# A change to a kernel

A Trainium2 kernel in Tile. Each change is traced through the code before it is run; then its result is given, and at the end why.

## The inputs

From the reference program:

~~~python
kernel_name = 'mk_seq_preln_d1_jaxref_r8_549cf1'
_drawn_inputs = setup_inputs
def setup_inputs(seed: int=0):
    np.random.seed(seed)
    _w = jnp.asarray
    def _L0_attn_setup():
        import jax, jax.numpy as jnp
        import numpy as np
        EPS = 1e-05
        HEADS = 16
        DIM_HEAD = 64
        SCALE = DIM_HEAD ** (-0.5)
        def _layernorm(x, g, b):
            mu = jnp.mean(x, axis=-1, keepdims=True)
            var = jnp.var(x, axis=-1, keepdims=True)
            return (x - mu) * jax.lax.rsqrt(var + EPS) * g + b
        key = jax.random.key(seed)
        ks = jax.random.split(key, 4)
        b, n, dim = (2, 256, 128)
        inner = HEADS * DIM_HEAD
        x = jax.random.normal(ks[0], (b, n, dim), dtype=jnp.float32)
        Wq = jax.random.normal(ks[1], (dim, inner), dtype=jnp.float32) * dim ** (-0.5)
        Wkv = jax.random.normal(ks[2], (dim, 2 * DIM_HEAD), dtype=jnp.float32) * dim ** (-0.5)
        Wo = jax.random.normal(ks[3], (inner, dim), dtype=jnp.float32) * inner ** (-0.5)
        return {'x': x, 'ln1_g': jnp.ones((dim,), jnp.float32), 'ln1_b': jnp.zeros((dim,), jnp.float32), 'Wq': Wq, 'Wkv': Wkv, 'Wo': Wo, 'ln2_g': jnp.ones((dim,), jnp.float32), 'ln2_b': jnp.zeros((dim,), jnp.float32)}
    _L0_attn_in = _L0_attn_setup()
    def _L0_ffn_setup():
        import jax, jax.numpy as jnp
        import numpy as np
        H = 128
        F = 512
        E = 8
        TOP_K = 2
        B, S = (1, 256)
        key = jax.random.key(seed)
        k0, k1, k2, k3 = jax.random.split(key, 4)
        hidden_states = jax.random.normal(k0, (B, S, H), dtype=jnp.float32)
        gate_w = jax.random.normal(k1, (E, H), dtype=jnp.float32) * 0.02
        gate_up_w = jax.random.normal(k2, (E, 2 * F, H), dtype=jnp.float32) * 0.02
        down_w = jax.random.normal(k3, (E, H, F), dtype=jnp.float32) * 0.02
        return {'hidden_states': hidden_states, 'gate_w': gate_w, 'gate_up_w': gate_up_w, 'down_w': down_w}
    _L0_ffn_in = _L0_ffn_setup()
    _d = {'L0_attn_x': _L0_attn_in['x'], 'L0_attn_ln1_g': _L0_attn_in['ln1_g'], 'L0_attn_ln1_b': _L0_attn_in['ln1_b'], 'L0_attn_Wq': _L0_attn_in['Wq'], 'L0_attn_Wkv': _L0_attn_in['Wkv'], 'L0_attn_Wo': _L0_attn_in['Wo'], 'L0_attn_ln2_g': _L0_attn_in['ln2_g'], 'L0_attn_ln2_b': _L0_attn_in['ln2_b'], 'L0_ffn_gate_w': _L0_ffn_in['gate_w'], 'L0_ffn_gate_up_w': _L0_ffn_in['gate_up_w'], 'L0_ffn_down_w': _L0_ffn_in['down_w']}
    _x0 = _d['L0_attn_x']
    _d['L0_attn_x'] = jax.random.normal(jax.random.fold_in(jax.random.key(seed), 1), (4, 512, 128), dtype=_x0.dtype)
    del _x0
    return _d
def setup_inputs(seed=0):
    import zlib
    import numpy as np
    out = dict(_drawn_inputs(seed))
    spreads = {'L0_attn_ln1_g': (1.0, 0.2),
     'L0_attn_ln1_b': (0.0, 0.1),
     'L0_attn_ln2_g': (1.0, 0.2),
     'L0_attn_ln2_b': (0.0, 0.1)}
    factors = {'L0_ffn_gate_w': 8.0, 'L0_ffn_gate_up_w': 8.0, 'L0_ffn_down_w': 8.0}
    for name, (base, spread) in spreads.items():
        noise = np.random.default_rng([zlib.crc32(name.encode()), seed]).standard_normal(out[name].shape)
        drawn = base * np.exp(spread * noise) if base else spread * noise
        out[name] = jnp.asarray(drawn.astype(out[name].dtype))
    for name, factor in factors.items():
        out[name] = (out[name] * factor).astype(out[name].dtype)
    return out
~~~

## The kernel

This version passes the check below.

~~~python
import math
from contextlib import ExitStack
import concourse.bass as bass
import concourse.tile as tile
from concourse import mybir
from concourse.masks import make_identity
from concourse._compat import with_exitstack
F32 = mybir.dt.float32
I32 = mybir.dt.int32
U32 = mybir.dt.uint32
AF = mybir.ActivationFunctionType
ALU = mybir.AluOpType
AX = mybir.AxisListType
EPS = 1e-05
HEADS = 16
DH = 64
SCALE = DH ** (-0.5)
TURN = 5
PE, REST = True, False
TOP_K = 2
WIDE = 128
ROW = 144
NONE = 8192
@with_exitstack
def tile_attention_then_moe(
    ctx: ExitStack,
    tc: tile.TileContext,
    x: bass.AP,
    g1: bass.AP,
    b1: bass.AP,
    wq: bass.AP,
    wkv: bass.AP,
    wo: bass.AP,
    g2: bass.AP,
    b2: bass.AP,
    gate_t: bass.AP,
    gu_t: bass.AP,
    down_t: bass.AP,
    out: bass.AP,
):
    nc = tc.nc
    P = 128
    B, S, D = x.shape
    NT = S // P
    NP = HEADS // 2
    E, F2 = gu_t.shape[1:]
    F = F2 // 2
    NF = F // P
    const = ctx.enter_context(tc.tile_pool(name="const", bufs=1))
    p2 = ctx.enter_context(tc.tile_pool(name="p2", bufs=2))
    p1 = ctx.enter_context(tc.tile_pool(name="p1", bufs=1))
    once = ctx.enter_context(tc.tile_pool(name="once", bufs=1))
    p6 = ctx.enter_context(tc.tile_pool(name="p6", bufs=7))
    p4 = ctx.enter_context(tc.tile_pool(name="p4", bufs=4))
    p9 = ctx.enter_context(tc.tile_pool(name="p9", bufs=9))
    p11 = ctx.enter_context(tc.tile_pool(name="p11", bufs=11))
    p3 = ctx.enter_context(tc.tile_pool(name="p3", bufs=3))
    small = ctx.enter_context(tc.tile_pool(name="small", bufs=4))
    ps_sc = ctx.enter_context(tc.tile_pool(name="ps_sc", bufs=2, space=bass.MemoryType.PSUM))
    ps_tp = ctx.enter_context(tc.tile_pool(name="ps_tp", bufs=3, space=bass.MemoryType.PSUM))
    ps_av = ctx.enter_context(tc.tile_pool(name="ps_av", bufs=1, space=bass.MemoryType.PSUM))
    N = B * S
    FULL = [
        max(0, ((b + 1) * S * TOP_K - E * (WIDE - 1) + WIDE - 1) // WIDE) for b in range(B - 1)
    ]
    STARTS = [0] + FULL
    TILES = STARTS[-1] + (N * TOP_K - STARTS[-1] * WIDE + E * (WIDE - 1)) // WIDE
    STARTS.append(TILES)
    spare = E * N
    dram = ctx.enter_context(tc.tile_pool(name="dram", bufs=1, space=bass.MemoryType.DRAM))
    slots = dram.tile([E * N + 2 * P, ROW], F32, tag="slots", name="slots")
    parts = dram.tile([TOP_K * N, D], F32, tag="parts", name="parts")
    xs = []
    for b in range(B):
        xb = const.tile([P, NT, D], F32, tag=f"x{b}", name=f"x{b}")
        nc.sync.dma_start(xb, x[b].rearrange("(p c) d -> p c d", p=P))
        xs.append(xb)
    g1_sb = const.tile([P, 1], F32, tag="g1", name="g1_sb")
    b1_sb = const.tile([P, 1], F32, tag="b1", name="b1_sb")
    nc.scalar.dma_start(g1_sb, g1.rearrange("(p o) -> p o", o=1))
    nc.scalar.dma_start(b1_sb, b1.rearrange("(p o) -> p o", o=1))
    wkk = const.tile([P, 2, DH], F32, tag="wkk", name="wkk")
    wv = const.tile([P, DH], F32, tag="wv", name="wv")
    for j in range(2):
        nc.scalar.dma_start(wkk[:, j, :], wkv[:, 0:DH])
    nc.scalar.dma_start(wv, wkv[:, DH : 2 * DH])
    wq_sb = const.tile([P, NP, P], F32, tag="wq", name="wq_sb")
    nc.scalar.dma_start(wq_sb, wq.rearrange("d (c i) -> d c i", i=P))
    wo_sb = const.tile([P, NP, D], F32, tag="wo", name="wo_sb")
    nc.sync.dma_start(wo_sb, wo.rearrange("(c p) d -> p c d", p=P))
    g2_sb = const.tile([P, D], F32, tag="g2", name="g2_sb")
    b2_sb = const.tile([P, D], F32, tag="b2", name="b2_sb")
    nc.sync.dma_start(g2_sb, g2.partition_broadcast(P))
    nc.sync.dma_start(b2_sb, b2.partition_broadcast(P))
    gate_sb = const.tile([P, E], F32, tag="gate", name="gate_sb")
    nc.sync.dma_start(gate_sb, gate_t)
    ident = const.tile([P, P], F32, tag="ident", name="ident")
    make_identity(nc, ident)
    neg_half = const.tile([P, NT], F32, tag="neg_half", name="neg_half")
    nc.gpsimd.memset(neg_half, -0.5)
    euler = const.tile([P, NT], F32, tag="euler", name="euler")
    nc.gpsimd.memset(euler, math.e)
    rank = const.tile([P, NT, E], F32, tag="rank", name="rank")
    for e in range(E):
        nc.gpsimd.memset(rank[:, :, e : e + 1], float(E - e))
    below = const.tile([P, 2, P], F32, tag="below", name="below")
    nc.gpsimd.memset(below, 1.0)
    nc.gpsimd.affine_select(
        below[:, 0, :], below[:, 0, :], [[1, P]], ALU.is_gt, 0.0, base=0, channel_multiplier=-1
    )
    def numbers(what, shape, pattern, base=0, channel=0):
        t = const.tile(shape, F32, tag=what, name=what)
        nc.gpsimd.iota(
            t, pattern, base=base, channel_multiplier=channel, allow_small_or_imprecise_dtypes=True
        )
        return t
    token = numbers("token", [P, B, NT], [[TOP_K * S, B], [1, NT]], base=-NONE, channel=TOP_K * NT)
    first = numbers("first", [P, E], [[N, E]])
    expert = numbers("expert", [P, E], [[1, E]])
    tile_no = numbers("tile_no", [P, TILES], [[1, TILES]])
    tile_at = numbers("tile_at", [P, TILES], [[WIDE, TILES]], base=-spare)
    full = numbers("full", [P, N // WIDE + 1], [[WIDE, N // WIDE + 1]])
    upto = const.tile([P, E, E], F32, tag="upto", name="upto")
    nc.gpsimd.memset(upto, 1.0)
    nc.gpsimd.affine_select(
        upto, upto, [[1, E], [-1, E]], ALU.is_ge, 0.0, base=0, channel_multiplier=0
    )
    some = const.tile([P, NT + 1, E], F32, tag="some", name="some")
    nc.gpsimd.memset(some, 0.0)
    free = const.tile([P, E], F32, tag="free", name="free")
    nc.gpsimd.tensor_copy(free, first)
    taken = const.tile([P, E], F32, tag="taken", name="taken")
    nc.gpsimd.tensor_copy(taken, first)
    gap = const.tile([1, 1], F32, tag="gap", name="gap")
    PER = 10
    assert WIDE <= 2 * P and (E * N + 2 * P) % (PER * P) == 0
    blank = p2.tile([P, PER, ROW], F32, tag="exT", name="blank")
    nc.gpsimd.memset(blank, 0.0)
    for g in range(0, (E * N + 2 * P) // P, PER):
        nc.sync.dma_start(
            slots[g * P : (g + PER) * P, :].rearrange("(g p) d -> p g d", p=P), blank
        )
    def moments(src, tag, twice=False, st=None):
        n = src.shape[1]
        if st is None:
            st = small.tile([P, n, 6], F32, tag="st", name=f"st_{tag}")
            for c in range(n):
                nc.vector.bn_stats(st[:, c, :], src[:, c, :])
            yield
        mv = small.tile([P, n, 2], F32, tag="mv", name=f"mv_{tag}")
        for c in range(n):
            nc.vector.bn_aggr(mv[:, c, :], st[:, c, :])
        ve = small.tile([P, n], F32, tag="ve", name=f"ve_{tag}")
        if twice:
            nc.vector.tensor_scalar(ve, mv[:, :, 1], 1.0 + EPS, EPS * EPS, ALU.mult, ALU.add)
        else:
            nc.vector.tensor_scalar_add(ve, mv[:, :, 1], EPS)
        rstd = small.tile([P, n], F32, tag="rstd", name=f"rstd_{tag}")
        nc.gpsimd.tensor_tensor(rstd, ve, neg_half[:, 0:n], ALU.pow)
        return mv, rstd
    def normalize(dst, src, tag, twice=False):
        mv, rstd = yield from moments(src, tag, twice)
        n = src.shape[1]
        less = small.tile([P, n], F32, tag="less", name=f"less_{tag}")
        nc.gpsimd.tensor_tensor(less, mv[:, :, 0], rstd, ALU.mult)
        nc.gpsimd.tensor_scalar_mul(less, less, -1.0)
        yield
        for c in range(n):
            nc.scalar.activation(
                dst[:, c, :], src[:, c, :], AF.Identity, bias=less[:, c : c + 1],
                scale=rstd[:, c : c + 1],
            )
    def pause(n):
        for _ in range(n):
            yield
    def apart(others, scatter):
        for other in others + (read if others is filled else []):
            tc.declare_no_dep(scatter.ins, other.ins, reason="each token's rows are its own")
        others.append(scatter)
        nc.gpsimd.memset(gap, 0.0)
    def follow(ins, scatters):
        for scatter in scatters:
            tc.add_manual_dep(
                ins.ins, scatter.ins.name,
                mybir.DependencyInfo(mybir.DependencyClass.Sync, mybir.DependencyReason.DATA),
                reason="reads what was scattered",
            )
    def project(b):
        xn = p2.tile([P, NT, D], F32, tag="ln", name=f"xn_{b}")
        yield from normalize(xn, xs[b], f"a{b}", twice=True)
        yield PE
        tp = ps_tp.tile([P, NT, P], F32, tag="tp", name=f"tp_x_{b}")
        for c in range(NT):
            nc.tensor.transpose(tp[:, c, :], xn[:, c, :], ident)
        xnT = p1.tile([P, NT, P], F32, tag="xnT", name=f"xnT_{b}")
        nc.vector.tensor_scalar(xnT, tp, g1_sb, b1_sb, ALU.mult, ALU.add)
        xnT_flat = xnT.rearrange("p c t -> p (c t)")
        yield PE
        kp = ps_tp.tile([P, S], F32, tag="tp", name=f"kp_{b}")
        nc.tensor.matmul(kp, wkk.rearrange("p j d -> p (j d)"), xnT_flat, start=True, stop=True)
        kT = p2.tile([P, S], F32, tag="kT", name=f"kT_{b}")
        nc.vector.tensor_copy(kT, kp)
        v = p2.tile([P, NT, DH], F32, tag="v", name=f"v_{b}")
        qT = []
        if b > 0:
            yield PE
        for c in range(NP):
            qp = ps_tp.tile([P, S], F32, tag="tp", name=f"qp_{b}_{c}")
            nc.tensor.matmul(qp, wq_sb[:, c, :], xnT_flat, start=True, stop=True)
            qT.append(p9.tile([P, S], F32, tag="qT", name=f"qT_{b}_{c}"))
            nc.scalar.mul(qT[c], qp, SCALE)
            qkv[b] = qT, kT, v
            yield PE
            if c == 0:
                vp = ps_tp.tile([P, NT, DH], F32, tag="tp", name=f"vp_{b}")
                for t in range(NT):
                    nc.tensor.matmul(vp[:, t, :], xnT[:, t, :], wv, start=True, stop=True)
                nc.vector.tensor_copy(v, vp)
                yield PE
    def scores(b, p, t):
        qT, kT, _ = qkv[b]
        sc = ps_sc.tile([P, 2, S], F32, tag="sc", name=f"sc_{b}_{p}_{t}")
        for j in range(2):
            half = slice(j * DH, (j + 1) * DH)
            nc.tensor.matmul(
                sc[:, j, :], qT[p][half, t * P : (t + 1) * P], kT[half, :], start=True, stop=True
            )
        return sc
    def largest(b, p, t, sc):
        nmax = small.tile([P, 2], F32, tag="nmax", bufs=6, name=f"nmax_{b}_{p}_{t}")
        nc.vector.tensor_reduce(nmax, sc, AX.X, ALU.max, negate=True)
        return sc, nmax
    def weigh(b, p, t, sc, nmax):
        ex = p6.tile([P, 2, S], F32, tag="ex", name=f"ex_{b}_{p}_{t}")
        den = small.tile([P, 2], F32, tag="den", bufs=6, name=f"den_{b}_{p}_{t}")
        for j in range(2):
            nc.scalar.activation(
                ex[:, j, :], sc[:, j, :], AF.Exp, bias=nmax[:, j : j + 1],
                accum_out=den[:, j : j + 1],
            )
        return ex, den
    def divide(b, p, t, ex, den):
        rden = small.tile([P, 2], F32, tag="rden", bufs=6, name=f"rden_{b}_{p}_{t}")
        nc.vector.reciprocal(rden, den)
        nc.gpsimd.tensor_scalar_mul(ex[:, 0, :], ex[:, 0, :], rden[:, 0:1])
        nc.vector.tensor_scalar_mul(ex[:, 1, :], ex[:, 1, :], rden[:, 1:2])
    def turn(b, p, t, ex, exT):
        copies = []
        for j in range(2):
            tp = ps_tp.tile([P, NT, P], F32, tag="tp", name=f"tp_{b}_{p}_{t}_{j}")
            for c in range(NT):
                nc.tensor.transpose(tp[:, c, :], ex[:, j, c * P : (c + 1) * P], ident)
            copies.append((exT[:, j, :, t * P : (t + 1) * P], tp))
        return copies
    def values(b, p, exT, oT):
        v = qkv[b][2]
        av = ps_av.tile([P, S], F32, tag="av", name=f"av_{b}_{p}")
        for c in range(NT):
            for j in range(2):
                nc.tensor.matmul(
                    av[j * DH : (j + 1) * DH, :], v[:, c, :], exT[:, j, c, :],
                    start=(c == 0), stop=(c == NT - 1),
                )
            if c < NT - 1:
                yield
        oT[p] = p11.tile([P, S], F32, tag="oT", name=f"oT_{b}_{p}")
        nc.scalar.copy(oT[p], av)
        if p == NP - 1:
            others.append([output(b, oT), PE])
        yield
    def output(b, oT):
        late = b == B - 1
        y = p2.tile([P, NT, D], F32, tag="y", name=f"y_at_{b}")
        if late:
            st = small.tile([P, NT, 6], F32, tag="st", name=f"st_c{b}")
        nc.gpsimd.tensor_tensor(
            xs[b], xs[b], b2_sb.unsqueeze(1).to_broadcast([P, NT, D]), ALU.add
        )
        for t in range(NT):
            yp = ps_tp.tile([P, D], F32, tag="tp", name=f"yp_{b}_{t}")
            for c in range(NP):
                nc.tensor.matmul(
                    yp, oT[c][:, t * P : (t + 1) * P], wo_sb[:, c, :],
                    start=(c == 0), stop=(c == NP - 1),
                )
            nc.scalar.copy(y[:, t, :], yp)
            if late and t > 0:
                nc.vector.bn_stats(st[:, t - 1, :], y[:, t - 1, :])
            yield PE if t < NT - 1 else REST
        if late:
            nc.vector.bn_stats(st[:, NT - 1, :], y[:, NT - 1, :])
            yield from pause(1)
            yield from between_late(b, y, st)
        else:
            yield from between(b, y)
        yield from route(b, *hs.pop(b))
    def advance(queue, on_pe=None):
        for row in list(queue):
            while on_pe is None or row[1] == on_pe:
                try:
                    row[1] = next(row[0]) or REST
                except StopIteration:
                    queue.remove(row)
                    break
                return
    def attention():
        steps = [
            (b, p, t) for b in range(B) for p in range(NP) for t in range(NT)
        ]
        end = len(steps)
        held, exTs, oTs, rows, aheads = {}, {}, {}, [], []
        tiles = experts()
        aheads.append([project(0), REST])
        while 0 not in qkv:
            advance(aheads)
        def score(i):
            held[i] = largest(*steps[i], scores(*steps[i]))
        def softmax(i):
            held[i] = weigh(*steps[i], *held[i])
        def pieces(on_pe):
            advance(others, on_pe if i < end else None)
            advance(aheads, on_pe)
        for i in range(0, end + TURN, 2):
            if 0 < i <= end:
                divide(*steps[i - 1], *held[i - 1])
            if i % (NP * NT) == 10 and steps[i][0] + 1 < B:
                b = steps[i][0] + 1
                aheads.append([project(b), REST])
            if i < end:
                score(i)
                score(i + 1)
            else:
                next(tiles)
            pieces(True)
            if i < NP:
                advance(aheads, True)
            for s in (i - TURN, i - TURN + 1):
                copies = []
                if 0 <= s < end:
                    b, p, t = steps[s]
                    if t == 0:
                        exTs[b, p] = p2.tile([P, 2, NT, S], F32, tag="exT", name=f"exT_{b}_{p}")
                    copies = turn(b, p, t, held.pop(s)[0], exTs[b, p])
                    nc.scalar.copy(*copies[0])
                    if s == i - TURN:
                        nc.vector.tensor_copy(*copies[1])
                    if t == NT - 1:
                        oT = oTs.setdefault(b, [None] * NP)
                        rows.append([values(b, p, exTs.pop((b, p)), oT), REST])
                if i < end:
                    softmax(s + TURN)
                if s > i - TURN and copies:
                    nc.scalar.copy(*copies[1])
            pieces(False)
            if i >= end:
                next(tiles)
            advance(rows)
            advance(rows)
            if i < end:
                divide(*steps[i], *held[i])
            pieces(False)
            if i in (end - 4, end - 2):
                next(tiles)
        while rows:
            advance(rows)
        for _ in tiles:
            advance(others)
    def between(g, y):
        yn = p2.tile([P, NT, D], F32, tag="ln2", name=f"yn_{g}")
        yield from normalize(yn, y, f"c{g}")
        yield
        nc.gpsimd.tensor_tensor(yn, yn, g2_sb.unsqueeze(1).to_broadcast([P, NT, D]), ALU.mult)
        yield
        nc.gpsimd.tensor_tensor(xs[g], xs[g], yn, ALU.add)
        yield
        hn = p2.tile([P, NT, ROW], F32, tag="hn", name=f"hn_{g}")
        yield from normalize(hn[:, :, 0:D], xs[g], f"d{g}")
        yield PE
        hs[g] = hn, turned(g, hn)
        yield PE
    def between_late(g, y, st):
        mv, rstd = yield from moments(y, f"c{g}", st=st)
        yield
        xg = xs[g]
        yn = p2.tile([P, NT, D], F32, tag="ln2", name=f"yn_{g}")
        for c in range(NT):
            nc.vector.scalar_tensor_tensor(
                yn[:, c, :], y[:, c, :], mv[:, c, 0:1], g2_sb, ALU.subtract, ALU.mult
            )
        yield
        yield from pause(1)
        for c in range(NT):
            nc.vector.scalar_tensor_tensor(
                xg[:, c, :], yn[:, c, :], rstd[:, c : c + 1], xg[:, c, :], ALU.mult, ALU.add
            )
        yield
        hn = p2.tile([P, NT, ROW], F32, tag="hn", name=f"hn_{g}")
        mv, rstd = yield from moments(xg, f"d{g}")
        yield from pause(2)
        for c in range(NT):
            nc.vector.tensor_scalar(
                hn[:, c, 0:D], xg[:, c, :], mv[:, c, 0:1], rstd[:, c : c + 1],
                ALU.subtract, ALU.mult,
            )
        yield from pause(1)
        yield PE
        hs[g] = hn, turned(g, hn)
        yield from pause(1)
        yield PE
    def turned(g, hn):
        tp = ps_tp.tile([P, NT, P], F32, tag="tp", name=f"tp_h_{g}")
        for c in range(NT):
            nc.tensor.transpose(tp[:, c, :], hn[:, c, 0:D], ident)
        hT = p1.tile([P, NT, P], F32, tag="hT", name=f"hT_{g}")
        nc.vector.tensor_copy(hT, tp)
        return hT
    def route(g, hn, hT):
        n = NT
        late = g == B - 1
        def t1(what):
            return small.tile([P, n], F32, tag=what, name=f"{what}_{g}")
        def t8(what):
            return small.tile([P, n, E], F32, tag=what, name=f"{what}_{g}")
        def wide(a):
            return a.unsqueeze(2).to_broadcast([P, n, E])
        hits = small.tile([P, TOP_K, n, E], F32, tag="hits", bufs=2, name=f"hits_{g}")
        def first_largest(a, m, what, hit):
            eq, r = t8("eq_" + what), t1("r_" + what)
            nc.vector.tensor_tensor(eq, a, wide(m), ALU.is_equal)
            nc.vector.tensor_tensor(eq, eq, rank[:, 0:n, :], ALU.mult)
            nc.vector.tensor_reduce(r, eq, AX.X, ALU.max)
            nc.vector.tensor_tensor(hit, eq, wide(r), ALU.is_equal)
        lp = ps_tp.tile([P, n, E], F32, tag="tp", name=f"lp_{g}")
        for c in range(n):
            nc.tensor.matmul(lp[:, c, :], hT[:, c, :], gate_sb, start=True, stop=True)
        yield
        lmax, lg = t1("lmax"), t8("lg")
        nc.vector.tensor_reduce(lmax, lp, AX.X, ALU.max)
        nc.vector.tensor_tensor(lg, lp, wide(lmax), ALU.subtract)
        first_largest(lp, lmax, "a", hits[:, 0])
        yield
        rest, second = t8("rest"), t1("second")
        nc.vector.scalar_tensor_tensor(rest, hits[:, 0], -3e38, lg, ALU.mult, ALU.add)
        nc.vector.tensor_reduce(second, rest, AX.X, ALU.max)
        power = t1("power")
        nc.gpsimd.tensor_tensor(power, euler, second, ALU.pow)
        first_largest(rest, second, "b", hits[:, 1])
        yield
        top = t8("top")
        nc.vector.tensor_tensor(top, hits[:, 0], hits[:, 1], ALU.add)
        for c in range(n):
            nc.vector.tensor_tensor(some[:, c + 1], some[:, c], top[:, c], ALU.add)
        yield
        weight = small.tile([P, TOP_K, n], F32, tag="weight", name=f"weight_{g}")
        both = t1("both")
        nc.vector.tensor_scalar_add(both, power, 1.0)
        nc.vector.reciprocal(weight[:, 0], both)
        nc.vector.tensor_tensor(weight[:, 1], weight[:, 0], power, ALU.mult)
        won = small.tile([P, TOP_K, n, E], F32, tag="won", bufs=2, name=f"won_{g}")
        for k in range(TOP_K):
            nc.vector.tensor_tensor(won[:, k], hits[:, k], wide(weight[:, k]), ALU.mult)
        nc.vector.tensor_tensor(hn[:, :, D : D + E], won[:, 0], won[:, 1], ALU.add)
        row = t8("row")
        nc.vector.tensor_tensor(row, top, wide(token[:, g, :]), ALU.mult)
        nc.vector.scalar_tensor_tensor(
            hn[:, :, D + E :], hits[:, 1], float(NT), row, ALU.mult, ALU.add
        )
        if late:
            yield from pause(1)
        yield PE
        cp = ps_tp.tile([P, 2, E], F32, tag="tp", name=f"cp_{g}")
        for i in range(2):
            nc.tensor.matmul(cp[:, i], below[:, i, :], some[:, n], start=True, stop=True)
        yield
        base, at = small.tile([P, E], F32, tag="base", name=f"base_{g}"), t8("at")
        nc.vector.tensor_tensor(base, free, cp[:, 0], ALU.add)
        nc.vector.tensor_tensor(
            at, some[:, 0:n], base.unsqueeze(1).to_broadcast([P, n, E]), ALU.add
        )
        nc.vector.tensor_tensor(free, free, cp[:, 1], ALU.add)
        hit_at = small.tile([P, TOP_K, n, E], F32, tag="hit_at", bufs=2, name=f"hit_at_{g}")
        nc.vector.tensor_tensor(
            hit_at, hits, at.unsqueeze(1).to_broadcast([P, TOP_K, n, E]), ALU.mult
        )
        slot = small.tile([P, TOP_K, n], F32, tag="slot", bufs=2, name=f"slot_{g}")
        nc.vector.tensor_reduce(slot, hit_at, AX.X, ALU.add)
        index = small.tile([P, TOP_K, n], U32, tag="index", bufs=2, name=f"index_{g}")
        nc.vector.tensor_copy(index, slot)
        planning = plan(g)
        for c in range(n):
            for k in range(TOP_K):
                yield
                apart(filled, nc.gpsimd.indirect_dma_start(
                    slots, bass.IndirectOffsetOnAxis(ap=index[:, k, c : c + 1], axis=0),
                    hn[:, c, :], None,
                ))
                if c * TOP_K + k < 4:
                    next(planning, None)
        for _ in planning:
            pass
    def plan(g):
        T = STARTS[g + 1] - STARTS[g]
        if T == 0:
            return
        last = g == B - 1
        def t8(what, n):
            return once.tile([P, n, E], F32, tag=what, name=f"{what}_{g}")
        def t1(what):
            return once.tile([P, E], F32, tag=what, name=f"{what}_{g}")
        def over(a, n):
            return a.unsqueeze(1).to_broadcast([P, n, E])
        def across(a, n):
            return a.unsqueeze(2).to_broadcast([P, a.shape[1], n])
        count = t1("count")
        nc.vector.tensor_tensor(count, free, taken, ALU.subtract)
        most = N // WIDE
        more = once.tile([P, E, most], F32, tag="more", name=f"more_{g}")
        nc.vector.tensor_tensor(
            more, across(count, most),
            full[:, 0 if last else 1 :][:, 0:most].unsqueeze(1).to_broadcast([P, E, most]),
            ALU.is_gt if last else ALU.is_ge,
        )
        need = t1("need")
        nc.vector.tensor_reduce(need, more, AX.X, ALU.add)
        sums = t8("sums", E)
        nc.vector.tensor_tensor(sums, over(need, E), upto, ALU.mult)
        ends = t1("ends")
        nc.vector.tensor_reduce(ends, sums, AX.X, ALU.add)
        yield
        begins = t1("begins")
        nc.vector.tensor_tensor(begins, ends, need, ALU.subtract)
        mine = const.tile([P, T, E], F32, tag=f"mine{g}", name=f"mine_{g}")
        past = t8("past", T)
        no = tile_no[:, 0:T]
        nc.vector.tensor_tensor(mine, across(no, E), over(begins, T), ALU.is_ge)
        nc.vector.tensor_tensor(past, across(no, E), over(ends, T), ALU.is_ge)
        nc.vector.tensor_tensor(mine, mine, past, ALU.subtract)
        yield
        shift = t1("shift")
        nc.vector.scalar_tensor_tensor(shift, begins, -float(WIDE), taken, ALU.mult, ALU.add)
        which = once.tile([P, 2, T], F32, tag="which", name=f"which_{g}")
        nc.vector.tensor_tensor(past, mine, over(expert, T), ALU.mult)
        nc.vector.tensor_reduce(which[:, 0, :], past, AX.X, ALU.add)
        yield
        where = t8("where", T)
        nc.vector.tensor_tensor(where, across(tile_at[:, 0:T], E), over(shift, T), ALU.add)
        nc.vector.tensor_tensor(where, where, mine, ALU.mult)
        nc.vector.tensor_reduce(which[:, 1, :], where, AX.X, ALU.add)
        nc.vector.tensor_scalar_add(which[:, 1, :], which[:, 1, :], float(spare))
        table = const.tile([P, 2, T], I32, tag=f"table{g}", name=f"table_{g}")
        nc.vector.tensor_copy(table, which)
        if not last:
            tiles = t1("tiles")
            nc.vector.tensor_reduce(tiles, mine.rearrange("p t e -> p e t"), AX.X, ALU.add)
            nc.vector.scalar_tensor_tensor(taken, tiles, float(WIDE), taken, ALU.mult, ALU.add)
        yield
        for t in range(T):
            plans[STARTS[g] + t] = (
                mine[:, t : t + 1, :], table[0:1, 0, t : t + 1], table[0:1, 1, t : t + 1],
                list(filled),
            )
    def experts():
        NCH = WIDE // P
        GF = S // WIDE
        def value(at, most):
            return nc.values_load(
                at, engines=[mybir.EngineType.SP], min_val=0, max_val=most,
                skip_runtime_bounds_check_because="plan() bounds it: a tile is of an expert or spare",
            )
        got = {}
        def load(t):
            while t not in plans:
                assert others
                advance(others)
            mine, e_at, slot_at, scatters = plans[t]
            e = value(e_at, E - 1)
            at = value(slot_at, spare)
            gu = p4.tile([P, F2], F32, tag="gu", name=f"gu_{t}")
            dn = p4.tile([P, NF, D], F32, tag="down", name=f"down_{t}")
            xt = p4.tile([P, NCH, ROW], F32, tag="xt", name=f"xt_{t}")
            rows = nc.sync.dma_start(
                xt, slots[bass.ds(at, WIDE), :].rearrange("(c p) d -> p c d", p=P)
            )
            follow(rows, scatters)
            for scatter in filled[len(scatters) :]:
                tc.declare_no_dep(rows.ins, scatter.ins, reason="to slots that no tile has yet")
            read.append(rows)
            nc.sync.dma_start(gu, gu_t[:, bass.ds(e, 1), :].rearrange("p o f -> p (o f)"))
            nc.sync.dma_start(dn, down_t[:, bass.ds(e, 1)].rearrange("p o f d -> p (o f) d"))
            got[t] = xt, gu, dn
        def prepare(t):
            xt, gu, dn = got[t]
            tp = ps_tp.tile([P, NCH, P], F32, tag="tp", name=f"tp_e_{t}")
            for c in range(NCH):
                nc.tensor.transpose(tp[:, c, :], xt[:, c, 0:D], ident)
            xT = p2.tile([P, NCH * P], F32, tag="xeT", name=f"xeT_{t}")
            nc.scalar.copy(xT, tp.rearrange("p c t -> p (c t)"))
            of = small.tile([P, NCH, 2, E], F32, tag="of", name=f"of_{t}")
            nc.vector.tensor_tensor(
                of, xt[:, :, D:].rearrange("p c (i e) -> p c i e", i=2),
                plans[t][0].unsqueeze(1).to_broadcast([P, NCH, 2, E]), ALU.mult,
            )
            w = small.tile([P, NCH, 2], F32, tag="w", name=f"w_{t}")
            nc.vector.tensor_reduce(w, of, AX.X, ALU.add)
            row = small.tile([P, NCH], U32, tag="row", name=f"row_{t}")
            nc.vector.tensor_scalar_add(row, w[:, :, 1], float(NONE))
            act = p2.tile([P, NF, WIDE], F32, tag="act", name=f"act_{t}")
            got[t] = xT, gu, dn, w, row, act
        def up(t, f0):
            xT, gu, act = got[t][0], got[t][1], got[t][5]
            ps = ps_sc.tile([P, 2, GF, WIDE], F32, tag="sc", name=f"gu_{t}_{f0}")
            for g in range(GF):
                for j in range(2):
                    at = j * F + (f0 + g) * P
                    nc.tensor.matmul(
                        ps[:, j, g, :], gu[:, at : at + P], xT, start=True, stop=True
                    )
            yield
            ge = p3.tile([P, GF, WIDE], F32, tag="ge", name=f"ge_{t}_{f0}")
            nc.scalar.activation(ge, ps[:, 0], AF.Gelu)
            nc.vector.tensor_tensor(act[:, f0 : f0 + GF, :], ge, ps[:, 1], ALU.mult)
        def down(t):
            _, _, dn, w, row, act = got.pop(t)
            ps = ps_tp.tile([P, NCH, D], F32, tag="tp", name=f"dn_{t}")
            for c in range(NCH):
                for f in range(NF):
                    nc.tensor.matmul(
                        ps[:, c, :], act[:, f, c * P : (c + 1) * P], dn[:, f, :],
                        start=(f == 0), stop=(f == NF - 1),
                    )
            y = p3.tile([P, NCH, D], F32, tag="ye", name=f"ye_{t}")
            nc.vector.tensor_tensor(
                y, ps, w[:, :, 0:1].to_broadcast([P, NCH, D]), ALU.mult
            )
            for c in range(NCH):
                apart(added, nc.gpsimd.indirect_dma_start(
                    parts, bass.IndirectOffsetOnAxis(ap=row[:, c : c + 1], axis=0),
                    y[:, c, :], None, bounds_check=TOP_K * N - 1, oob_is_err=False,
                ))
        def ahead(t):
            for u in (t + 1, t + 2):
                if u < TILES and u not in loaded and (u in plans or u == t + 1):
                    load(u)
                    loaded.add(u)
        loaded = set()
        ahead(-1)
        yield
        ahead(0)
        prepare(0)
        yield
        for t in range(TILES):
            yield from up(t, 0)
            yield
            halves = range(S // WIDE, NF, S // WIDE)
            if t + 1 < TILES and not halves:
                if t + 1 not in loaded:
                    ahead(t)
                prepare(t + 1)
            if t > 0:
                down(t - 1)
                ahead(t)
                yield
            if t + 1 < TILES and halves:
                prepare(t + 1)
            for f0 in halves:
                yield from up(t, f0)
                yield
        down(TILES - 1)
        both = parts.rearrange("(b p r) d -> b p r d", b=B, p=P)
        yy = p2.tile([P, B, TOP_K * NT, D], F32, tag="exT", name="yy")
        for b in range(B):
            follow(nc.sync.dma_start(yy[:, b], both[b]), added)
        for b in range(B):
            for k in range(TOP_K):
                nc.vector.tensor_tensor(
                    xs[b], xs[b], yy[:, b, k * NT : (k + 1) * NT], ALU.add
                )
            nc.scalar.dma_start(out[b].rearrange("(p c) d -> p c d", p=P), xs[b])
    hs, qkv, plans, others = {}, {}, {}, []
    filled, added = [], []
    read = []
    with tc.manual_schedule():
        attention()
_OUT = ((4, 512, 128), "float32")
def kernel(**inputs):
    import numpy as _np
    import concourse.bacc as _bacc
    import concourse.tile as _tile
    from concourse import mybir as _mybir
    from concourse.bass_utils import run_bass_kernel_spmd as _run
    def given(name):
        return _np.asarray(inputs["L0_" + name])
    gate_up, down = given("ffn_gate_up_w"), given("ffn_down_w")
    E, D, F = down.shape
    laid = {
        "x": given("attn_x"),
        "ln1_g": given("attn_ln1_g"),
        "ln1_b": given("attn_ln1_b"),
        "wq": given("attn_Wq"),
        "wkv": given("attn_Wkv"),
        "wo": given("attn_Wo"),
        "ln2_g": given("attn_ln2_g"),
        "ln2_b": given("attn_ln2_b"),
        "gate_t": given("ffn_gate_w").T,
        "gate_up_t": gate_up.transpose(2, 0, 1),
        "down_t": down.transpose(0, 2, 1).reshape(E, F // 128, 128, D).transpose(2, 0, 1, 3),
    }
    nc = _bacc.Bacc("TRN2", target_bir_lowering=False, num_devices=1)
    arrays, args = {}, []
    for name, a in laid.items():
        a = _np.ascontiguousarray(a)
        arrays[f"in_{name}_dram"] = a
        args.append(nc.dram_tensor(f"in_{name}_dram", a.shape, _mybir.dt.from_np(a.dtype), kind="ExternalInput").ap())
    args.append(nc.dram_tensor("out_0_dram", _OUT[0], _mybir.dt.from_np(_np.dtype(_OUT[1])), kind="ExternalOutput").ap())
    with _tile.TileContext(nc) as tc:
        tile_attention_then_moe(tc, *args)
    r = _run(nc, [arrays], core_ids=[0])
    return r.results[0]["out_0_dram"]
~~~

## The check

Each version is built for the chip and then run in the instruction-level simulator with its race detector on. The run must end, and the outputs must be finite and agree with the reference within bounds. A version can fail by a data race, a semaphore race, a deadlock, NaN or inf, wrong values, a read of memory that it has not written, or a refusal by the build. The simulator fills memory that was never written with NaN and refuses most reads of bytes that still belong to an earlier tile. Tile gives a tile its slot at its first write; tiles of one tag take their slots in the order in which the code first writes them, while other ready work may be reordered; a deadlock over slots is found when the kernel is built. The race detector takes semaphore waits and drains, with what follows from them, as order. Queue order serves between TensorE's matmuls and transposes, except in the row-tile case below; on another engine it does not order a compute instruction's write after an earlier compute instruction's read, whatever the distance. It also counts as data races, when nothing orders them, two engines on one PSUM bank and 32-partition quadrant, reads included; two matmuls from different row tiles of one tiling mode into one bank and quadrant; and two Pool instructions in which different Q7 cores both read or both write the same 16 partitions, the cores being counted from each operand's start partition. A wait on an engine's compute instruction covers its earlier compute instructions. Most reads of SBUF or PSUM bytes last written under another tensor's name are refused, padding included.

## Change 1, to the kernel above

~~~diff
--- before.py
+++ after.py
@@ -19,6 +19,7 @@
 PE, REST = True, False
 TOP_K = 2
 WIDE = 128
+SETS = 4
 ROW = 144
 NONE = 8192
 @with_exitstack
@@ -63,7 +64,7 @@
     FULL = [
         max(0, ((b + 1) * S * TOP_K - E * (WIDE - 1) + WIDE - 1) // WIDE) for b in range(B - 1)
     ]
-    STARTS = [0] + FULL
+    STARTS = [0, 0] + FULL[1:]
     TILES = STARTS[-1] + (N * TOP_K - STARTS[-1] * WIDE + E * (WIDE - 1)) // WIDE
     STARTS.append(TILES)
     spare = E * N
@@ -117,8 +118,6 @@
     token = numbers("token", [P, B, NT], [[TOP_K * S, B], [1, NT]], base=-NONE, channel=TOP_K * NT)
     first = numbers("first", [P, E], [[N, E]])
     expert = numbers("expert", [P, E], [[1, E]])
-    tile_no = numbers("tile_no", [P, TILES], [[1, TILES]])
-    tile_at = numbers("tile_at", [P, TILES], [[WIDE, TILES]], base=-spare)
     full = numbers("full", [P, N // WIDE + 1], [[WIDE, N // WIDE + 1]])
     upto = const.tile([P, E, E], F32, tag="upto", name="upto")
     nc.gpsimd.memset(upto, 1.0)
@@ -494,7 +493,7 @@
                     slots, bass.IndirectOffsetOnAxis(ap=index[:, k, c : c + 1], axis=0),
                     hn[:, c, :], None,
                 ))
-                if c * TOP_K + k < 4:
+                if c * TOP_K + k < 5:
                     next(planning, None)
         for _ in planning:
             pass
@@ -527,27 +526,45 @@
         ends = t1("ends")
         nc.vector.tensor_reduce(ends, sums, AX.X, ALU.add)
         yield
+        no = once.tile([P, T], F32, tag="no", name=f"no_{g}")
+        n = 0
+        for r in range(SETS):
+            mine_too = len(range(r, T, SETS))
+            nc.gpsimd.iota(
+                no[:, r::SETS], [[1, mine_too]], base=n, channel_multiplier=0,
+                allow_small_or_imprecise_dtypes=True,
+            )
+            n += mine_too
         begins = t1("begins")
         nc.vector.tensor_tensor(begins, ends, need, ALU.subtract)
         mine = const.tile([P, T, E], F32, tag=f"mine{g}", name=f"mine_{g}")
         past = t8("past", T)
-        no = tile_no[:, 0:T]
         nc.vector.tensor_tensor(mine, across(no, E), over(begins, T), ALU.is_ge)
         nc.vector.tensor_tensor(past, across(no, E), over(ends, T), ALU.is_ge)
         nc.vector.tensor_tensor(mine, mine, past, ALU.subtract)
         yield
         shift = t1("shift")
         nc.vector.scalar_tensor_tensor(shift, begins, -float(WIDE), taken, ALU.mult, ALU.add)
-        which = once.tile([P, 2, T], F32, tag="which", name=f"which_{g}")
+        nc.vector.tensor_scalar_add(shift, shift, -float(spare))
+        which = once.tile([P, 3, T], F32, tag="which", name=f"which_{g}")
         nc.vector.tensor_tensor(past, mine, over(expert, T), ALU.mult)
         nc.vector.tensor_reduce(which[:, 0, :], past, AX.X, ALU.add)
         yield
         where = t8("where", T)
-        nc.vector.tensor_tensor(where, across(tile_at[:, 0:T], E), over(shift, T), ALU.add)
+        nc.vector.scalar_tensor_tensor(
+            where, across(no, E), float(WIDE), over(shift, T), ALU.mult, ALU.add
+        )
         nc.vector.tensor_tensor(where, where, mine, ALU.mult)
         nc.vector.tensor_reduce(which[:, 1, :], where, AX.X, ALU.add)
         nc.vector.tensor_scalar_add(which[:, 1, :], which[:, 1, :], float(spare))
-        table = const.tile([P, 2, T], I32, tag=f"table{g}", name=f"table_{g}")
+        yield
+        other = t8("other", T - SETS)
+        nc.vector.scalar_tensor_tensor(
+            other, mine[:, 0 : T - SETS, :], 0.0, mine[:, SETS:, :], ALU.is_equal, ALU.mult
+        )
+        nc.vector.memset(which[:, 2, 0:SETS], 1.0)
+        nc.vector.tensor_reduce(which[:, 2, SETS:], other, AX.X, ALU.add)
+        table = const.tile([P, 3, T], I32, tag=f"table{g}", name=f"table_{g}")
         nc.vector.tensor_copy(table, which)
         if not last:
             tiles = t1("tiles")
@@ -556,7 +573,7 @@
         yield
         for t in range(T):
             plans[STARTS[g] + t] = (
-                mine[:, t : t + 1, :], table[0:1, 0, t : t + 1], table[0:1, 1, t : t + 1],
+                mine[:, t : t + 1, :], [table[0:1, i, t : t + 1] for i in range(3 if t >= SETS else 2)],
                 list(filled),
             )
     def experts():
@@ -572,9 +589,10 @@
             while t not in plans:
                 assert others
                 advance(others)
-            mine, e_at, slot_at, scatters = plans[t]
-            e = value(e_at, E - 1)
-            at = value(slot_at, spare)
+            _, given, scatters = plans[t]
+            e = value(given[0], E - 1)
+            at = value(given[1], spare)
+            new = {"cond": value(given[2], 1)} if len(given) > 2 else {}
             gu = p4.tile([P, F2], F32, tag="gu", name=f"gu_{t}")
             dn = p4.tile([P, NF, D], F32, tag="down", name=f"down_{t}")
             xt = p4.tile([P, NCH, ROW], F32, tag="xt", name=f"xt_{t}")
@@ -585,8 +603,12 @@
             for scatter in filled[len(scatters) :]:
                 tc.declare_no_dep(rows.ins, scatter.ins, reason="to slots that no tile has yet")
             read.append(rows)
-            nc.sync.dma_start(gu, gu_t[:, bass.ds(e, 1), :].rearrange("p o f -> p (o f)"))
-            nc.sync.dma_start(dn, down_t[:, bass.ds(e, 1)].rearrange("p o f d -> p (o f) d"))
+            nc.sync.dma_start(
+                gu, gu_t[:, bass.ds(e, 1), :].rearrange("p o f -> p (o f)"), **new
+            )
+            nc.sync.dma_start(
+                dn, down_t[:, bass.ds(e, 1)].rearrange("p o f d -> p (o f) d"), **new
+            )
             got[t] = xt, gu, dn
         def prepare(t):
             xt, gu, dn = got[t]
~~~

### Trace

1. The hunks, in order.
- `SETS = 4`: a constant equal to `bufs=4` of pool `p4` (tags `gu`, `down`, `xt`).
- `STARTS = [0, 0] + FULL[1:]`: batch 0 plans no tiles; `TILES` is recomputed.
- `tile_no` and `tile_at` removed from `const`: two Pool iotas go.
- `< 5`: one more `next(planning, None)` among the scatters.
- New tile `no` (pool `once`, tag `no`), written by four strided Pool iotas; `no = tile_no[:, 0:T]` goes.
- `shift` lowered by `spare`; `which` grows to `[P, 3, T]`; `where` built from `no`.
- New `yield`; new tile `other` `[P, T-4, E]`; `which[:, 2]` written by a memset and a reduce; `table` grows to three rows.
- `plans[...]` carries two or three table entries.
- `load`: a third `values_load` on SP; the `gu` and `dn` DMAs take `cond=`.

2. Tile counts. S=512, E=8, WIDE=128, N=2048. `FULL[b] = ((b+1)*1024 - 1016 + 127)//128`: 135//128=1, 1159//128=9, 2183//128=17. Before, `STARTS` = [0,1,9,17]; now [0,0,9,17]. `TILES` = 17 + (4096 - 2176 + 1016)//128 = 17+22 = 39. T is 0, 9, 8, 22 for g = 0..3. Are 9 full tiles present after batch 1? `plan(0)` returns at `if T == 0`, so `taken` stays `first`; 2048 assignments less at most 8×127 partial leave at least 1032, so 9 tiles. Every T used exceeds 4, so `T - SETS` is 5, 4, 18.

3. When is tile 0 first needed? `next(tiles)` first runs at `i == end - 4` = 124, and `load` advances `others` until `t in plans`. Plan 1 comes from `route(1)`, which follows batch 1's attention (steps 32 to 63), well before 124.

4. The iotas. For T=9: r=0 writes t=0,4,8 with 0,1,2; r=1 writes t=1,5 with 3,4; r=2 writes t=2,6 with 5,6; r=3 writes t=3,7 with 7,8. So `no` = [0,3,5,7,1,4,6,8,2], a permutation with `no[t+4] = no[t]+1`. For T=8: [0,2,4,6,1,3,5,7]. For T=22: bases 0, 6, 12, 17 with counts 6, 6, 5, 5, total 22. Every column of `no` is written under its name before `across(no, E)` reads it. All four iotas start at partition 0, so each Q7 core writes its own 16 partitions. The operand is SBUF, legal for Pool. Tile orders the DVE reads after them, and the next plan's `no` takes the single slot after release.

5. `where`. Before: `t*128 - spare + shift`. Now: `no*128 + (shift - spare)`, times `mine`, reduced, plus `spare`. With `no` in place of t it is the same formula; magnitudes stay near 16384+2816, exact in fp32. A spare tile (`mine` all zero) gets `spare` as before. The `tiles` count from `mine` is unaffected by the permutation.

6. The yields. `plan` now has five yields, and `< 5` gives five `next` calls; `for _ in planning` drains the last segment that fills `plans`. `list(filled)` is therefore taken after all eight scatters of the batch, as the reads need.

7. Row 2 of `which`. `other[t, e] = (mine[t, e] == 0) * mine[t+4, e]`, summed over e: 1 when tile t+4 has an expert that tile t lacks, otherwise 0. A spare tile at t+4 also gets 0. Columns 0..3 are set by `nc.vector.memset(which[:, 2, 0:SETS], 1.0)` and 4..T-1 by the reduce, so `tensor_copy(table, which)` reads only written bytes. Both SBUF inputs start at partition 0. Growth of `other` is at most 18×8×4 = 576 bytes.

8. How often is the flag 0? In plan 1 the counts average 2048/8 = 256 per expert, so `need` is about 1 or 2 each and sums to at least 9. The pairs tested are logical tiles (0,1), (3,4), (5,6), (7,8), (1,2). An expert with two tiles on such a pair gives 0. In plan 3 the 22 tiles include spares at the high numbers; at most 4096-2176 = 1920 assignments remain, about 15 to 22 tiles, and 18 consecutive pairs are tested over only 8 experts. At most 8 expert starts exist among 22 logical numbers, so at most 8 of the 18 flags are 1. At least 10 flags are 0 for any input.

9. What happens at flag 0? `load(t)` creates `gu = p4.tile(..., tag="gu", name=f"gu_{t}")` and `dn = p4.tile(..., name=f"down_{t}")` afresh. Their only writers are the two `dma_start(..., **new)`. If `cond` skips the DMA when the value is 0, nothing is written under `gu_{t}`. The slot keeps bytes last written as an earlier `gu_{u}`. Then `up(t, 0)` runs `nc.tensor.matmul(ps[:, j, g, :], gu[:, at : at + P], xT, ...)`, reading them under the name `gu_{t}`. The check refuses most reads of bytes last written under another tensor's name. No printed line rewrites or renames them.

10. Would the slot at least hold the right expert? The change assumes `gu_t` lands on the slot of `gu_{t-4}`. Example: `gu_4` is first written after `gu_0` to `gu_3`. Tile draws slots from a free pool at the first write. `gu_0` is released after `up(0)`, so slot reuse at distance 4 is plausible but no printed line fixes it. Even with the right slot, the name differs: step 9 stands. With a spare at t+4 the weights are stale too, though its rows are dropped by `bounds_check`; the matmul still reads them. The first possible point is global tile 4 (logical 1 against logical 0), when expert 0 holds two full tiles; the latest is within plan 3.

11. Remaining places. What `cond` does to the completion semaphore of a skipped DMA is not printed, and the Trainium skill does not say; a hang on a missing increment cannot be derived here. Whether `dma_start` accepts `cond`, and whether a third SP register per load fits, is not printed either. `value(given[2], 1)` reads `table` row 2, written in step 7 and bounded by 1. The first four tiles of each plan carry no `cond` and always load. Removing the two constant iotas drops only waits on tiles that no line reads any more.

12. Weighing. The planning arithmetic, the permutation and the new small tiles close. The conditional weight loads do not: by step 8 a skip is certain on every schedule and input, and by step 9 the following matmul reads a `gu` slot still holding an earlier tile's bytes. A build refusal of `cond` or a hang would come earlier but cannot be derived here. Wrong values from a different slot would come after the refused read. The forecast is a refused read of another tile's data in `up`.

Verdict before the run: it reads memory that it has not written, or goes out of bounds (chance of passing: 10 in 100).

### Result

The version read memory that it had not written, or went out of bounds.

~~~text
RuntimeError: Attempt to read data for sbuf tensor gu_7_5075 (id: 885) accessed memory that's potentially conflicting with
  - gu_3_4785 (line 596, id: 836)
~~~

## Trying a fix

Step 9 found this fault. At flag 0, gu_7_5075 (id 885) gets no write, and its slot still holds gu_3_4785 (id 836, to which line 596 belongs), four tiles earlier. A repair can give both weights one lasting tile per set; dn has the same slip.

~~~diff
--- before.py
+++ after.py
@@ -586,4 +586,6 @@
             )
         got = {}
+        gus = [p4.tile([P, F2], F32, tag="gu", name=f"gu_{s}") for s in range(SETS)]
+        dns = [p4.tile([P, NF, D], F32, tag="down", name=f"down_{s}") for s in range(SETS)]
         def load(t):
             while t not in plans:
@@ -594,6 +596,5 @@
             at = value(given[1], spare)
             new = {"cond": value(given[2], 1)} if len(given) > 2 else {}
-            gu = p4.tile([P, F2], F32, tag="gu", name=f"gu_{t}")
-            dn = p4.tile([P, NF, D], F32, tag="down", name=f"down_{t}")
+            gu, dn = gus[t % SETS], dns[t % SETS]
             xt = p4.tile([P, NCH, ROW], F32, tag="xt", name=f"xt_{t}")
             rows = nc.sync.dma_start(
~~~

A skipped load now leaves bytes under the name that the matmul reads, in the set filled four tiles earlier. Each plan's first four loads are unconditional. `ahead(t)` reaches at most t+2, whose set was last read by `down(t-2)`, already traced, so rewrites wait for those reads. Four tiles on four slots keep the space total. The remaining risk is how a skipped DMA's order is judged, though the failing run reached a read after a skip. Chance of passing: 85 in 100.

The patched version passed the check.

The run confirms that lasting `gus` and `dns`, indexed by `t % SETS`, satisfy the check with the skips still in place, though the patched version was not run on a chip. The patch cures the fault and gives up no part of the change: four tiles of each tag use the four slots of `p4` as before. The `down` half is the same mend, but no run tested it alone.

## Why change 1 failed

The deciding rule comes from the check: most reads of bytes last written under another tensor's name are refused, this matmul's read of `gu_7` among them. The kernel before the change met it because both weight DMAs ran for every tile, so each fresh `gu` and `dn` was written under its own name before a matmul read it.

On a chip (not run), tile 7 would read the `gu` weights it needed, since the message shows that its slot held those of tile 3, of the same expert; the message does not show the slot of `down_7`. No printed line fixes that distance of four for every tile, so harm is unclear.

The trace in hindsight. The forecast was right. Step 9 decided it, with step 8 showing that skips are certain.

The counts in step 8 hold. Plans 1 and 2 take exactly 17 full tiles, so exactly 4096-2176 = 1920 assignments remain. Spread over 8 experts they need 15 to 22 tiles, 15 only when every count is a multiple of 128.

The runs settle several doubts. Step 10's slot distance of four holds for tile 7 over tile 3. Step 11 left others open: the build accepted `cond` and the third `values_load`, and no hang came first. The patched version then ran to its end with the conditional loads in it, so in the simulator a skipped DMA left no wait unmet. Step 9 assumed that `cond` 0 skips the DMA, which the message supports.

To carry over. When a load is made conditional so that a buffer keeps its earlier contents, check that the reader uses the same lasting tile that was written before, not a fresh `tile()` of a rotating tag whose only writer is the skippable DMA.
